# A change to a kernel

A Trainium2 kernel in raw Bass. Each change is traced through the code before it is run; then its result is given, and at the end why.

## The inputs

From the reference program:

~~~python
kernel_name = 'mk_xattn_ffn_d2_seqx_r4_91e8bc'
~~~

The reference program's inputs, by name, type and shape:

~~~text
x: float32 [4, 512, 512]
ctx_1024: float32 [4, 512, 256]
L0_xattn_in_proj_w: float32 [512, 256]
L0_xattn_conv_w: float32 [512, 1, 4]
L0_xattn_conv_b: float32 [512]
L0_xattn_x_proj_w: float32 [48, 512]
L0_xattn_dt_proj_w: float32 [512, 16]
L0_xattn_dt_proj_b: float32 [512]
L0_xattn_A_log: float32 [512, 16]
L0_xattn_D: float32 [512]
L0_ffn_Wr: float32 [512, 32]
L0_ffn_Wg: float32 [32, 512, 352]
L0_ffn_Wu: float32 [32, 512, 352]
L0_ffn_Wd: float32 [32, 352, 512]
L0_ffn_Wsg: float32 [512, 1408]
L0_ffn_Wsu: float32 [512, 1408]
L0_ffn_Wsd: float32 [1408, 512]
L0_ffn_Wse: float32 [512, 1]
L1_xattn_Wq: float32 [512, 512]
L1_xattn_bq: float32 [512]
L1_xattn_Wk: float32 [256, 512]
L1_xattn_bk: float32 [512]
L1_xattn_Wv: float32 [256, 512]
L1_xattn_bv: float32 [512]
L1_xattn_Wkv_dca: float32 [256, 1024]
L1_xattn_bkv_dca: float32 [1024]
L1_xattn_qn_w: float32 [32]
L1_xattn_qn_b: float32 [32]
L1_xattn_kn_w: float32 [32]
L1_xattn_kn_b: float32 [32]
L1_xattn_kn_dca_w: float32 [32]
L1_xattn_kn_dca_b: float32 [32]
L1_xattn_Wo: float32 [512, 512]
L1_xattn_bo: float32 [512]
L1_ffn_router_w: float32 [512, 32]
L1_ffn_router_bias: float32 [32]
L1_ffn_w_gate: float32 [32, 512, 256]
L1_ffn_w_up: float32 [32, 512, 256]
L1_ffn_w_down: float32 [32, 256, 512]
L1_ffn_sw_gate: float32 [512, 512]
L1_ffn_sw_up: float32 [512, 512]
L1_ffn_sw_down: float32 [512, 512]
~~~

## The kernel

This version passes the check below. Parts that the changes do not touch are left out, as marked.

~~~python
from contextlib import ExitStack
import numpy as np
import concourse.bass as bass
from concourse import mybir
F32 = mybir.dt.float32
BF16 = mybir.dt.bfloat16
I32 = mybir.dt.int32
ALU = mybir.AluOpType
ACT = mybir.ActivationFunctionType
AX_X = mybir.AxisListType.X
P = 128
B, S, H = 4, 512, 512
T = B * S
NT = T // P
TB = S // P
KH = H // P
# ... lines 17 to 21 left out
E = 32
# ... lines 23 to 27 left out
HALF = P // 2
# ... lines 29 to 37 left out
GROUPS_HELD = 6
# ... lines 39 to 49 left out
def bc(ap, axis, n):
    u = ap.unsqueeze(axis)
    shape = list(u.shape)
    shape[axis] = n
    return u.to_broadcast(shape)
def hold(eng, sem, value, held):
# ... lines 56 to 63 stand in the diff
        return self.ctx.enter_context(self.nc.psum_tensor(name, shape, F32))
    def sem(self, name):
        self.sems.append(self.nc.alloc_semaphore(name))
        return self.sems[-1]
    def sem0(self, name):
        self.from0.append(self.sem(name))
        return self.from0[-1]
    def adopt(self, sems):
        self.sems.extend(sems)
# ... lines 73 to 83 stand in the diff
    c["ones_bf"] = pl.sb("ones_bf", [P, P], BF16)
    c["before_bf"] = pl.sb("before_bf", [P, P], BF16)
    c["slot0"] = pl.sb("slot0", [P, E])
# ... lines 87 to 90 left out
    c["held"] = pl.sem("held")
    with ExitStack() as ctx, nc.Block() as block:
        own = lambda name, shape, dt=F32: ctx.enter_context(nc.sbuf_tensor(name, shape, dt))
# ... lines 94 to 97 left out
        def _(pool):
# ... lines 99 to 103 left out
            pool.iota(idx_i[:, :], [[CAP, E]], base=1, channel_multiplier=0).then_inc(filled, 1)
            pool.iota(tile_i[:, :], [[1, 3]], base=0, channel_multiplier=3).then_inc(filled, 1)
# ... lines 106 to 111 left out
        def _(dve):
# ... lines 113 to 115 left out
            dve.tensor_reduce(c["stack"][:, :], c["ident"][:, :].rearrange("p (q e) -> p e q", e=E), AX_X, ALU.add)\
               .then_inc(cast, 1)
            dve.tensor_copy(c["slot0"][:, :], idx_i[:, :]).then_inc(cast, 1)
# ... lines 119 to 126 stand in the diff
        w_in = pl.sb("w_in", [P, KC, H])
        w_xp = pl.sb("w_xp", [P, KH, XD])
        w_dt = pl.sb("w_dt", [RK, H])
# ... lines 130 to 146 left out
        w1 = pl.sb("w1", [P, TB, S])
        gate = pl.sb("gate", [P, TB, S])
# ... lines 149 to 154 left out
        ve = pl.sb("ve", [P, NT])
        rs = pl.sb("rs", [P, NT])
# ... lines 157 to 160 left out
        sem = {n: pl.sem0("m_" + n) for n in (
            "win", "weights", "xin", "ctxin", "pad", "aexp", "aneg", "diag", "inproj", "xpadc", "conv", "u", "xproj",
            "xdc", "bcout", "bcin0", "bcin1", "bcin2", "bcin3", "dtmm", "abs", "relu", "exp", "onep", "corr", "ln",
            "soft", "dtsum", "dt", "du", "dA", "dBu", "scan", "hc", "dterm", "sum", "stats", "ve", "rs", "nb", "gate", "yz",
            "tr", "xadd", "zfill", "tap", "tapped")}
        bcin = [sem[f"bcin{q}"] for q in range(RING)]
        n_zero = NSLOT0 // P
        flat = "p t s -> p (t s)"
        half = lambda h: slice(h * HB, (h + 1) * HB)
# ... lines 170 to 175 stand in the diff
                def context(b):
                    sp.dma_start(ctxT[:, :, :], I["ctxT"][:, b * S:(b + 1) * S].rearrange("(k p) n -> p k n", p=P))\
                      .then_inc(sem["ctxin"], 16)
# ... lines 179 to 190 left out
                sp.dma_start(w_in[:, :, :], I["in_projT"].rearrange("(k p) n -> p k n", p=P)).then_inc(sem["win"], 16)
# ... lines 192 to 213 left out
            def _(pool):
# ... lines 215 to 223 left out
                pool.wait_ge(sem["ve"], 1)
                pool.tensor_tensor(rs[:, :], ve[:, :], c["minus_half"][:, 0:NT], ALU.pow).then_inc(sem["rs"], 1)
# ... lines 226 to 240 left out
            def _(act):
# ... lines 242 to 262 left out
                def gates(b):
                    act.wait_ge(sem["nb"], 1)
                    act.wait_ge(sem["rs"], 1)
                    if b > 0:
                        act.wait_ge(sem["tr"], TB * b)
                    for t in range(TB):
                        j = b * TB + t
                        act.activation(gate[:, t, :], x[:, j, :], ACT.Silu, scale=rs[:, j:j + 1],
                                       bias=nb[:, j:j + 1]).then_inc(sem["gate"], 1)
# ... lines 272 to 291 left out
                def past_one(b):
                    for t in range(TB):
                        act.wait_ge(sem["exp"], TB * b + t + 1)
                        act.activation(w1[:, t, :], e1[:, t, :], ACT.Identity, bias=one[:, 0:1]).then_inc(sem["onep"], 1)
# ... lines 296 to 299 left out
                def added(b, ts):
                    for t in ts:
                        act.wait_ge(sem["tr"], TB * b + t + 1)
                        act.activation(x[:, b * TB + t, :], ps_w[:, t % 2, :], ACT.Copy).then_inc(sem["xadd"], 1)
# ... lines 304 to 358 left out
            def _(dve):
# ... lines 360 to 385 left out
                        dve.bn_stats(st[:, j, :], x[:, j, :]).then_inc(sem["stats"], 1)
                    dve.wait_ge(sem["stats"], NT)
                    for j in range(NT):
                        dve.bn_aggr(mv[:, j, :], st[:, j, :]).then_inc(sem["stats"], 1)
                    dve.wait_ge(sem["stats"], 2 * NT)
                    dve.tensor_scalar(ve[:, :], mv[:, :, 1], LN_EPS, None, ALU.add).then_inc(sem["ve"], 1)
                def offsets():
                    dve.wait_ge(sem["rs"], 1)
# ... lines 394 to 420 left out
                        dve.wait_ge(sem["gate"], TB * b + t + 1)
                        dve.wait_ge(sem["sum"], 2 * (NST * (b + 1) - 1) + t // HB + 1)
                        dve.tensor_tensor(gate[:, t, :], ps_y[:, t, :], gate[:, t, :], ALU.mult).then_inc(sem["yz"], 1)
                def added(b, ts):
                    for t in ts:
                        dve.wait_ge(sem["tr"], TB * b + t + 1)
                        xt = x[:, b * TB + t, :]
                        dve.tensor_tensor(xt, ps_w[:, t % 2, :], xt, ALU.add).then_inc(sem["xadd"], 1)
# ... lines 429 to 470 left out
            def _(pe):
# ... lines 472 to 478 left out
                            pe.wait_ge(sem["xadd"], TB * (b - 1))
# ... lines 480 to 515 left out
                def turned(b, ls):
                    for lt in ls:
                        pe.wait_ge(sem["yz"], TB * (b + 1))
                        if lt >= 2:
                            pe.wait_ge(sem["xadd"], TB * b + lt - 1)
                        elif b < B - 1:
                            pe.wait_ge(sem["dt"], TB * (b + 2))
                        else:
                            pe.wait_ge(sem["xadd"], TB * b)
# ... lines 525 to 534 left out
                        i.then_inc(sem["tr"], 1)
# ... lines 536 to 553 left out
                pe.wait_ge(sem["win"], 16)
# ... lines 555 to 590 left out
def select(dve, pause, step, ts, vals, m8, k, W, seg, gt, eq, cnt, cum):
    flat = "p t e -> p (t e)"
    at = slice(ts[0], ts[-1] + 1)
    gt, eq, cum, seg, cnt = gt[:, at, :], eq[:, at, :], cum[:, at, :], seg[:, at, :], cnt[:, at]
# ... lines 595 to 599 left out
    step(dve.tensor_tensor(gt, vals, kth, ALU.is_gt), wait=False)
    step(dve.tensor_tensor(eq, vals, kth, ALU.is_equal))
    step(dve.tensor_reduce(cnt, gt, AX_X, ALU.add), wait=False)
    step(dve.tensor_tensor_scan(cum.rearrange(flat), seg.rearrange(flat), eq.rearrange(flat), 0.0, ALU.mult, ALU.add))
# ... lines 604 to 607 left out
def write_slots(pool, D, route, n, reach):
# ... lines 609 to 612 left out
    pool.indirect_dma_start(D["xs1"][:, :], bass.IndirectOffsetOnAxis(route["scat"][:, t, k:k + 1], 0),
                            route["xn"][:, t, 0:H + 2 * K1 + 1], None, bounds_check=NSLOT1 - 1, oob_is_err=False)\
        .then_inc(written[n % LANES1], 16)
def route_stage(nc, c, I, D, x, L, route, ahead=None, out=None):
    K, FS = (K0, FS0) if L == 0 else (K1, FS1)
    FC = FS // P
    NR = E + 1 if L == 0 else E
    R = f"r{L}_"
    slots = D["xs0"] if L == 0 else D["xs1"]
    nslot = NSLOT0 if L == 0 else NSLOT1
# ... lines 623 to 630 stand in the diff
        wu = sb("wu", [P, KH, FS]) if L == 1 else route["wu"]
        wd = sb("wd", [P, FC, H])
        if L == 0:
            xn, xnT = route["xn"], route["xnT"]
        else:
            xn = route["xn"]
            xnT = sb("xnT", [P, B, KH, S])
        h = sb("h", [P, FC, S])
        sg = sb("sg", [P, 2, S])
        if L == 0:
            st = sb("st", [P, TB, 6])
            mv = sb("mv", [P, 2, TB, 2])
            ve = sb("ve", [P, 2, TB])
            rs = sb("rs", [P, 2, TB])
# ... lines 645 to 656 left out
        sel = sb("sel", [P, NT, E])
        hit = sb("hit", [P, TB, K, E])
        cum = hit[:, :, :, :].rearrange("p t k e -> p (t k) e")[:, 0:NT, :]
        pos = sb("pos", [P, NT, E])
# ... lines 661 to 664 left out
        gate = sb("gate", [P, NT])
        tk = sb("tk", [P, TB, K])
        token_i = sb("token_i", [P, NT], I32)
        seg = sb("seg", [P, NT, E])
        seg_t = sb("seg_t", [P, E, NT], BF16)
        few = seg[:, 0:2 * TB, :].rearrange("p (a t) e -> p a t e", a=2)
        if L == 1:
            bias = route["bias"]
            seg8 = sb("seg8", [P, NT, GR])
            sb_ = pos
# ... lines 675 to 692 left out
        lgT = [v[:, :, :].rearrange("p t e -> p (t e)") for v in (pos, sel)] if L == 0 else [sg[:, i, :] for i in range(2)]
        sem = {n: pl.sem(R + n) for n in (
            "win", "winfirst", "wdin", "wrin", "stats", "ve", "rs", "xn", "tr", "xnT", "logits", "lgT", "back", "lg", "centred", "score", "gate",
            "chain", "sel", "pos", "idx", "idx0", "g", "u", "sg", "h", "down", "xadd", "eid", "eidout", "iota", "ones", "seg", "xout", "ahead")}
        LANES = 4
        written = [pl.sem0(R + f"written{lane}") for lane in range(LANES)] if L == 0 else route["written"]
        tiled = "(k p) n -> p k n"
# ... lines 700 to 705 stand in the diff
            def _(sp):
                if L == 0:
                    sp.dma_start(wr[:, :, :], I["wr0"].rearrange(tiled, p=P)).then_inc(sem["wrin"], 16)
                for which, (f0, f1) in enumerate(parts):
                    for w, name in ((wg, "wsg"), (wu, "wsu")):
                        sp.dma_start(w[:, :, f0:f1], I[f"{name}{L}"][:, f0:f1].rearrange(tiled, p=P)).then_inc(win[which], 16)
                sp.dma_start(wd[:, :, :], I[f"wsd{L}"].rearrange(tiled, p=P)).then_inc(sem["wdin"], 16)
                if L == 0:
                    A, W, loads = route["A"], route["W"], [0]
                    def load(dst, src):
                        sp.dma_start(dst, src).then_inc(sem["ahead"], 16)
                        loads[0] += 1
                    for b in range(B):
                        sp.wait_ge(sem["xadd"], 1 + TB * (b + 1))
                        sp.dma_start(D["x0"][b * S:(b + 1) * S, :].rearrange("(t p) h -> p t h", p=P),
                                     x[:, b * TB:(b + 1) * TB, :]).then_inc(sem["xout"], 16)
                        if b == 0:
# ... lines 723 to 729 left out
                            sp.wait_ge(sem["xout"], 1 + 16)
                            load(A["wkd"], I["wkvd"][:, 0:H].rearrange(tiled, p=P))
                            load(A["wvd"], I["wkvd"][:, H:].rearrange(tiled, p=P))
                        if b == 1:
                            sp.wait_ge(sem["u"], 1 + 2 * FC)
                            load(A["wq"], I["wq"].rearrange(tiled, p=P))
                            sp.wait_ge(sem["xout"], 1 + 32)
# ... lines 737 to 740 left out
                        if b == 2:
# ... lines 742 to 746 left out
                            sp.wait_ge(sem["xout"], 1 + 48)
                            load(A["ctxT"], I["ctxT"][:, 0:S].rearrange(tiled, p=P))
                    sp.wait_ge(sem["xout"], 1 + 16 * B)
                    sp.wait_ge(sem["ahead"], 1 + 16 * loads[0])
                else:
# ... lines 752 to 754 left out
                    sp.wait_ge(sem["eid"], 1 + 1)
                    sp.dma_start(D["expert"].rearrange("(p a) o -> p (a o)", a=3), tei[:, :]).then_inc(sem["eidout"], 16)
                    for e in range(AHEAD):
                        expert_weights(sp, I, ahead, e, e, sem["ahead"])
                    for b in range(B):
                        sp.wait_ge(sem["xadd"], 1 + TB * (b + 1))
                        sp.dma_start(out[b * S:(b + 1) * S, :].rearrange("(t p) h -> p t h", p=P),
                                     x[:, b * TB:(b + 1) * TB, :]).then_inc(route["stored"], 16)
                    sp.wait_ge(sem["eidout"], 1 + 16)
                    sp.wait_ge(sem["ahead"], 1 + 48 * AHEAD)
            @block.gpsimd
            def _(pool):
                pool.memset(seg[:, :, :], 1.0).then_inc(sem["ones"], 1)
                pool.memset(seg_t[:, :, :], 1.0).then_inc(sem["ones"], 1)
                if L == 1:
                    pool.memset(seg8[:, :, :], 1.0).then_inc(sem["ones"], 1)
                pool.wait_ge(sem["ones"], 1 + 2 + L)
                pool.memset(seg[:, :, 0], 0.0).then_inc(sem["seg"], 1)
                pool.memset(seg_t[:, :, 0], 0.0).then_inc(sem["seg"], 1)
                if L == 1:
                    pool.memset(seg8[:, :, 0], 0.0).then_inc(sem["seg"], 1)
                pool.iota(token_i[:, :], [[P, NT]], base=1, channel_multiplier=1).then_inc(sem["iota"], 1)
                for b in range(B if L == 0 else 0):
                    pool.wait_ge(sem["ve"], 1 + b + 1)
                    pool.tensor_tensor(rs[:, b % 2, :], ve[:, b % 2, :], c["minus_half"][:, 0:TB], ALU.pow).then_inc(sem["rs"], 1)
                if L == 0:
                    for t in range(NT):
                        pool.wait_ge(sem["idx"], 1 + t // TB + 1)
# ... lines 783 to 791 left out
                else:
                    for n in range(EARLY):
                        if n < TB * K and n % K == 0:
                            pool.wait_ge(sem["idx0"], 1 + n // K + 1)
                        if n == TB * K:
                            pool.wait_ge(sem["idx"], 1 + B - 1)
                        write_slots(pool, D, route, n, 2)
            @block.scalar
            def _(act):
                def turned(b):
                    for t in range(b * TB, (b + 1) * TB):
                        act.wait_ge(sem["tr"], 1 + t + 1)
                        act.activation(xnT[:, b, :, (t % TB) * P:(t % TB + 1) * P],
                                       ps_t[:, t % 2, :].rearrange("p (k s) -> p k s", s=P), ACT.Copy).then_inc(sem["xnT"], 1)
                def row_logits(b):
                    act.wait_ge(sem["logits"], 1 + b + 1)
                    if b >= 2:
                        act.wait_ge(sem["back"], 1 + b - 1)
                    top = NR if L == 0 else P
                    act.activation(lgT[b % 2][0:top, :], ps_l[b % 2][0:top, :], ACT.Copy).then_inc(sem["lgT"], 1)
                def scores(b):
                    act.wait_ge(sem["back"], 1 + b + 1)
                    back = ps_l[b % 2][:, 0:TB * NR].rearrange("p (t e) -> p t e", e=NR)
                    if L == 0:
                        act.activation(lgs[:, b * TB:(b + 1) * TB, :], back, ACT.Copy).then_inc(sem["lg"], 1)
                    else:
                        act.activation(sc[:, b * TB:(b + 1) * TB, :], back, ACT.Sigmoid).then_inc(sem["lg"], 1)
                def gated(b, f):
# ... lines 820 to 825 left out
                    act.activation(sg[:, f % 2, :], ps_g[:, f % 2, :], ACT.Silu).then_inc(sem["sg"], 1)
# ... lines 827 to 837 left out
                    act.wait_ge(sem["lg"], 1 + B)
                    act.activation(gate[:, :], lgs[:, :, E], ACT.Sigmoid).then_inc(sem["gate"], 1)
                    act.wait_ge(sem["centred"], 1 + 1)
                    act.activation(sc[:, :, :], sc[:, :, :], ACT.Exp).then_inc(sem["score"], 1)
# ... lines 842 to 845 left out
            def _(dve):
                done = [0]
                def step(ins, wait=True):
                    ins.then_inc(sem["chain"], 1)
                    done[0] += 1
                    if wait:
                        dve.wait_ge(sem["chain"], 1 + done[0])
                    return ins
                def pause():
                    dve.sem_inc(c["held"], 1)
# ... lines 856 to 858 left out
                            dve.wait_ge(sem["stats"], 1 + 2 * TB * b)
                        dve.bn_stats(st[:, j, :], x[:, b * TB + j, :]).then_inc(sem["stats"], 1)
                    dve.wait_ge(sem["stats"], 1 + 2 * TB * b + TB)
                    for j in range(TB):
                        if b >= 2:
                            dve.wait_ge(sem["xn"], 1 + TB * (b - 1))
                        dve.bn_aggr(mv[:, b % 2, j, :], st[:, j, :]).then_inc(sem["stats"], 1)
                    dve.wait_ge(sem["stats"], 1 + 2 * TB * (b + 1))
                    if b >= 2:
                        dve.wait_ge(sem["rs"], 1 + b - 1)
                    dve.tensor_scalar(ve[:, b % 2, :], mv[:, b % 2, :, 1], LN_EPS, None, ALU.add).then_inc(sem["ve"], 1)
                def normalised(b):
                    if L == 0:
                        dve.wait_ge(sem["rs"], 1 + b + 1)
# ... lines 873 to 877 left out
                                          ALU.subtract, ALU.mult).then_inc(sem["xn"], 1)
                def product(b, f):
                    n = FC * b + f
                    dve.wait_ge(sem["sg"], 1 + n + 1)
                    dve.wait_ge(sem["u"], 1 + n + 1)
                    if f == 0:
                        dve.wait_ge(sem["down"], 1 + TB * b)
# ... lines 885 to 915 left out
                    dve.tensor_copy(xn[:, bt, H + K:H + 2 * K], ks).then_inc(sem["idx"], 1)
# ... lines 917 to 929 left out
                        dve.tensor_copy(xn[:, t, H + K:H + 2 * K], kt[:, 0:K]).then_inc(sem["idx0"], 1)
# ... lines 931 to 934 left out
                        dve.wait_ge(sem["down"], 1 + TB * b + j + 1)
# ... lines 936 to 938 left out
                                                     in1=xt, op0=ALU.mult, op1=ALU.add).then_inc(sem["xadd"], 1)
                        else:
                            dve.tensor_tensor(xt, ps_t[:, j % 2, :], xt, ALU.add).then_inc(sem["xadd"], 1)
# ... lines 942 to 950 left out
                    dve.wait_ge(sem["lg"], 1 + B)
                dve.wait_ge(sem["seg"], 1 + 2 + L)
                dve.wait_ge(sem["iota"], 1 + 1)
# ... lines 954 to 957 left out
                       .then_inc(sem["centred"], 1)
                    dve.wait_ge(sem["score"], 1 + 1)
# ... lines 960 to 964 left out
                        dve.wait_ge(sem["lg"], 1 + (half[-1] + 1) // TB)
# ... lines 966 to 985 left out
                chosen, so_far = (v[:, :, :].rearrange("p t e -> p (t e)") for v in (cum, eq))
# ... lines 987 to 991 left out
                dve.tensor_tensor(earlier[:, :, :], by_expert(so_far), sel[:, :, :], ALU.subtract).then_inc(sem["sel"], 1)
# ... lines 993 to 1000 left out
                dve.wait_ge(sem["pos"], 1 + 1)
# ... lines 1002 to 1024 left out
                    dve.tensor_copy(tei[:, :], te[:, :]).then_inc(sem["eid"], 1)
                if L == 0:
                    slots_of(0, base1, lambda: product(0, FIRST + 2))
                    dve.wait_ge(sem["gate"], 1 + 1)
# ... lines 1029 to 1046 left out
                else:
# ... lines 1048 to 1060 left out
                    held = tf[0:1, 0:GROUPS_HELD]
# ... lines 1062 to 1070 left out
            def _(pe):
                if L == 0:
                    pe.wait_ge(sem["wrin"], 1 + 16)
                def turn(b):
                    for t in range(b * TB, (b + 1) * TB):
                        pe.wait_ge(sem["xn"], 1 + t + 1)
                        if t >= 2:
                            pe.wait_ge(sem["xnT"], 1 + t - 1)
                        for k in range(KH):
                            i = pe.transpose(ps_t[:, t % 2, k * P:(k + 1) * P], xn[:, t, k * P:(k + 1) * P], c["ident"][:, :])
                        i.then_inc(sem["tr"], 1)
                def logits(b):
                    pe.wait_ge(sem["xnT"], 1 + TB * (b + 1))
                    if b >= 2:
                        pe.wait_ge(sem["lg"], 1 + b - 1)
# ... lines 1086 to 1091 left out
                    i.then_inc(sem["logits"], 1)
                def back(b):
                    pe.wait_ge(sem["lgT"], 1 + b + 1)
# ... lines 1095 to 1101 left out
                    i.then_inc(sem["back"], 1)
# ... lines 1103 to 1110 left out
                def positions():
                    pe.wait_ge(sem["sel"], 1 + 1)
                    pe.wait_ge(sem["lg"], 1 + B)
# ... lines 1114 to 1118 left out
                    i.then_inc(sem["pos"], 1)
                def down(b):
                    pe.wait_ge(sem["h"], 1 + FC * (b + 1))
                    for j in range(TB):
                        pe.wait_ge(sem["xadd"], 1 + (TB * b + j - 1 if j >= 2 else TB * b))
# ... lines 1124 to 1126 left out
                        i.then_inc(sem["down"], 1)
                for b in range(B):
# ... lines 1129 to 1134 left out
                    if b < FIRST:
                        if b == 0:
                            pe.wait_ge(win[0], 1 + 16 * 2)
                        chunk(0, b)
                back(B - 1)
                pe.wait_ge(sem["win"], 1 + 16 * 2)
# ... lines 1141 to 1144 left out
                pe.wait_ge(sem["wdin"], 1 + 16)
                down(0)
                for b in range(1, B):
                    for f in range(FC):
                        chunk(b, f)
                    down(b)
def attention_tiles(pl, xnT, x):
    a = {"xnT": xnT}
    flat = lambda b: xnT[:, b, :, :].rearrange("p k n -> p (k n)")
# ... lines 1154 to 1156 left out
    a["wq"] = xnT[:, 1, :, :]
    a["kd"] = flat(2)[:, 0:B * NG * ND].rearrange("p (b g n) -> p b g n", b=B, g=NG)
    a["dv"] = flat(2)[:, B * NG * ND:2 * B * NG * ND].rearrange("p (a g n) -> p a g n", a=2, g=NG)
    a["kT0"] = xnT[:, 3, :, :]
# ... lines 1161 to 1187 left out
def expert_stage0(nc, c, I, D, x, A, first, xs):
# ... lines 1189 to 1195 left out
    items = {1: [("K", 0)], 2: [("K", 1), ("KT", 0)], 3: [("K", 2), ("KT", 1)], 4: [("K", 3), ("KT", 2)],
             5: [("KD", 0), ("KT", 3)], 6: [("KDT", 0), ("VD", 0)], 7: [("VD", 1)]}
    number = {name: i for i, name in enumerate(n for t in sorted(items) for n in items[t])}
# ... lines 1199 to 1206 stand in the diff
        xsT = pl.sb("e0_xsT", [P, 2, KH, P])
        sg = pl.sb("e0_sg", [P, F0])
        h = pl.sb("e0_h", [P, 2, F0])
        hT = pl.sb("e0_hT", [P, 2, 3, P])
        yo = pl.sb("e0_yo", [P, RING, H])
# ... lines 1212 to 1215 left out
        which = pl.sb("e0_which", [P, 1])
# ... lines 1217 to 1220 left out
        dest = pl.sb("e0_dest", [P, RING, 1], I32)
# ... lines 1222 to 1236 left out
        sem = {n: pl.sem0("e0_" + n) for n in (
            "in0", "in1", "in2", "row0", "row1", "row2", "row3", "hin", "maskin", "tr", "xsT", "g", "u", "sg", "h", "htr", "hT",
            "down", "yo", "out", "preset", "iota", "named", "chosen", "rowed", "dest", "const", "ctxd", "meaned", "centred",
# ... lines 1240 to 1247 left out
        def landed(eng, name):
            eng.wait_ge(full[number[name] % 2], number[name] // 2 + 1)
        def emptied(ins, name):
# ... lines 1251 to 1256 stand in the diff
                def rows(t):
                    sp.dma_start(xs[:, t % XR, :], D["xs0"][t * P:(t + 1) * P, :]).then_inc(row_in[t % XR], 16)
                def fetch(t):
                    q = t % RING
                    if t >= RING:
                        sp.wait_ge(sem["down"], t - RING + 1)
                        sp.wait_ge(sem["dest"], t - RING + 1)
# ... lines 1264 to 1274 left out
            def _(pool):
                pool.iota(slot_i[:, :], [[P, TILES]], base=1, channel_multiplier=1).then_inc(sem["iota"], 1)
                pool.iota(spare_i[:, :], [[1, 1]], base=T + 1, channel_multiplier=1).then_inc(sem["iota"], 1)
# ... lines 1278 to 1283 left out
                pool.affine_select(out=which[:, :], in_=which[:, :], compare_op=ALU.is_ge, fill=0.0, base=-CAP,
                                   pattern=[[0, 1]], channel_multiplier=1).then_inc(sem["iota"], 1)
# ... lines 1286 to 1288 left out
                for i, (m, top, width, span) in enumerate(((mask_r, ND, HD, DCA), (mask_c, P, DCA, HD), (mask_b, P, HD, HD))):
# ... lines 1290 to 1292 left out
                def add(t):
                    pool.wait_ge(sem["yo"], t + 1)
                    if t > 0:
                        pool.wait_ge(sem["out"], 16 * t)
                    pool.indirect_dma_start(D["x0"][:, :], bass.IndirectOffsetOnAxis(dest[:, t % RING, 0:1], 0), yo[:, t % RING, :],
# ... lines 1298 to 1320 left out
            def _(act):
                def gate(t):
# ... lines 1323 to 1325 left out
                    act.activation(sg[:, :], ps_g[:, 0:F0], ACT.Silu).then_inc(sem["sg"], 1)
                def empty(t):
                    act.wait_ge(sem["down"], t + 1)
                    if t >= RING:
                        act.wait_ge(sem["out"], 16 * (t - RING + 1))
                    act.wait_ge(sem["chosen"], t + 1)
                    act.wait_ge(sem["dest"], t + 1)
                    act.activation(yo[:, t % RING, :], ps_o[:, t % 2, :], ACT.Copy, scale=wrow[:, t % RING, :]).then_inc(sem["yo"], 1)
# ... lines 1334 to 1365 left out
            def _(dve):
                def turned_rows(t):
                    dve.wait_ge(sem["tr"], t + 1)
                    if t >= 2:
                        dve.wait_ge(sem["u"], t - 1)
                    dve.tensor_copy(xsT[:, t % 2, :, :], ps_x[:, :].rearrange("p (k s) -> p k s", s=P)).then_inc(sem["xsT"], 1)
                def turned_hidden(t):
                    dve.wait_ge(sem["htr"], t + 1)
                    dve.tensor_copy(hT[:, t % 2, 0:2, :], ps_h[:, 0:2 * P].rearrange("p (c s) -> p c s", s=P))
                    dve.tensor_copy(hT[0:FR, t % 2, 2, :], ps_h[0:FR, 2 * P:3 * P]).then_inc(sem["hT"], 1)
                def product(t):
                    dve.wait_ge(sem["sg"], t + 1)
                    dve.wait_ge(sem["u"], t + 1)
                    dve.tensor_tensor(h[:, t % 2, :], ps_u[:, 0:F0], sg[:, :], ALU.mult).then_inc(sem["h"], 1)
# ... lines 1380 to 1385 left out
                        dve.wait_ge(sem["yo"], t - RING + 1)
# ... lines 1387 to 1392 left out
                    dve.tensor_reduce(wrow[:, q, :], mine[:, t % 2, :], AX_X, ALU.add).then_inc(sem["chosen"], 1)
# ... lines 1394 to 1396 left out
                    dve.tensor_tensor(dest[:, q, :], row_f[:, t % 2, :], which[:, :], ALU.add).then_inc(sem["dest"], 1)
                meant, centred = [0], [0]
# ... lines 1399 to 1401 left out
                        dve.wait_ge(sem["centred"], centred[0])
# ... lines 1403 to 1408 left out
                    dve.tensor_tensor(w, w, bc(m, 2, HD), ALU.subtract).then_inc(sem["centred"], 1)
# ... lines 1410 to 1455 left out
                dve.wait_ge(sem["iota"], 3)
                dve.tensor_copy(slot1[:, :], slot_i[:, :]).then_inc(sem["preset"], 1)
                dve.tensor_copy(spare1[:, :], spare_i[:, :]).then_inc(sem["preset"], 1)
                dve.wait_ge(sem["preset"], 2)
# ... lines 1460 to 1493 left out
            def _(pe):
                half = lambda z: slice(z * CAP, (z + 1) * CAP)
                ident = c["ident"]
                def turn_rows(t):
                    if t >= XR:
                        row_there(pe, t)
                    if t > 0:
                        pe.wait_ge(sem["xsT"], t)
                    for k in range(KH):
                        i = pe.transpose(ps_x[:, k * P:(k + 1) * P], row(t)[:, k:H:KH], ident[:, :])
                    i.then_inc(sem["tr"], 1)
                def up(t):
                    pe.wait_ge(sem["xsT"], t + 1)
# ... lines 1507 to 1509 left out
                    for ps, w, name in ((ps_g, "wg", "g"), (ps_u, "wu", "u")):
                        if t > 0:
                            pe.wait_ge(sem["sg"] if name == "g" else sem["h"], t)
# ... lines 1513 to 1518 left out
                def turn_hidden(t):
                    pe.wait_ge(sem["h"], t + 1)
                    if t > 0:
                        pe.wait_ge(sem["hT"], t)
                    for f, m in chunks:
                        i = pe.transpose(ps_h[0:m, f * P:(f + 1) * P], h[:, t % 2, f * P:f * P + m], ident[:, :])
                    i.then_inc(sem["htr"], 1)
                def down(t):
                    pe.wait_ge(sem["hT"], t + 1)
                    if t >= 2:
                        pe.wait_ge(sem["yo"], t - 1)
# ... lines 1530 to 1533 left out
                    i.then_inc(sem["down"], 1)
# ... lines 1535 to 1548 left out
                def key(j):
                    pe.wait_ge(sem["centred"], 2)
# ... lines 1551 to 1561 left out
                def dca_key():
                    pe.wait_ge(sem["centred"], 4)
# ... lines 1564 to 1568 left out
                for t in range(TILES):
# ... lines 1570 to 1584 left out
                    down(t)
def expert_weights(sp, I, W, e, s, sem):
    for a, name in ((0, "wg1"), (1, "wu1")):
        sp.dma_start(W["wgu"][:, s, :, a * F1:(a + 1) * F1], I[name][bass.ds(e, 1), :, :]
                     .rearrange("o (p k) f -> p (o k) f", k=KH)).then_inc(sem, 16)
    sp.dma_start(W["wd"][:, s, :, :], I["wd1"][bass.ds(e, 1), :, :]
# ... lines 1591 to 1598 stand in the diff
        PER = OUT // (2 * RING)
        ends, written, stored = route["ends"], route["written"], route["stored"]
        pl.adopt(written + [stored])
# ... lines 1602 to 1611 left out
        xsT = pl.sb("e1_xsT", [P, 2, KH, P])
        sg = pl.sb("e1_sg", [P, 2, F1])
        h = pl.sb("e1_h", [P, 2, F1])
        hT = pl.sb("e1_hT", [P, 2, NW, P])
        yo = pl.sb("e1_yo", [P, OUT, H])
        cgu = pl.sb("e1_cgu", [P, 2, KH, 2 * F1])
        cd = pl.sb("e1_cd", [P, 2, NW, H])
        ids = pl.sb("e1_ids", [1, 2 * NTILE1], I32)
# ... lines 1620 to 1623 left out
        apart = pl.sb("e1_apart", [1, 2 * NTILE1], I32)
        after_i = pl.sb("e1_afteri", [1, 2 * NTILE1], I32)
        after = pl.sb("e1_after", [1, 2 * NTILE1], I32)
# ... lines 1627 to 1632 left out
        dest = pl.sb("e1_dest", [HALF, OUT, 2], I32)
# ... lines 1634 to 1636 left out
        sem = {n: pl.sem("e1_" + n) for n in ("ids", "w0", "w1", "w2", "w3", "ready", "xsT", "gu", "sg", "h",
                                              "htr", "hT", "down", "yo", "added", "preset", "iota", "named", "chosen", "dest",
                                              "apart", "after", "cgu", "cd")}
# ... lines 1640 to 1644 left out
        ROUNDS = -(-NTILE1 // RING)
        LAST = NTILE1 - (ROUNDS - 1) * RING
        assert 1 < LAST <= RING
# ... lines 1648 to 1653 stand in the diff
            def _(sp):
                sp.dma_start(ids[0:1, :], D["expert"][0:2 * NTILE1, :].rearrange("n o -> o n")).then_inc(sem["ids"], 16)
                def announce(s, turn):
                    hold(sp, landed[s], 1 + 48 * (turn + (1 if s >= AHEAD else 0)), c["held"])
                    sp.sem_inc(sem["ready"], 1)
                def refill(e, q):
                    last = sp.value_load(ends[0:1, bass.ds(e, 1)], min_val=0, max_val=NTILE1)
                    hold(sp, sem["down"], 1 + last, c["held"])
# ... lines 1662 to 1673 left out
            def _(pool):
                pool.iota(slot_i[:, :], [[P, NTILE1]], base=1, channel_multiplier=1).then_inc(sem["iota"], 1)
                pool.iota(spare_i[:, :], [[HALF, 4]], base=T + 1, channel_multiplier=1).then_inc(sem["iota"], 1)
                pool.iota(after_i[:, :], [[32, NTILE1 // 2], [32, 2], [0, 2]], base=-32, channel_multiplier=0).then_inc(sem["iota"], 1)
                pool.iota(within_i[:, :], [[32, NTILE1 // 2], [0, 2]], base=0, channel_multiplier=0).then_inc(sem["iota"], 1)
# ... lines 1679 to 1683 left out
                pool.wait_ge(sem["after"], 1 + 2)
                def scatter(q, s):
                    pool.indirect_dma_start(out[:, :], bass.IndirectOffsetOnAxis(dest[:, q, s:s + 1], 0), yo[half(s), q, :], None,
                                            bounds_check=T + 2 * P - 1, oob_is_err=True, compute_op=ALU.add)\
                        .then_inc(out_of[q % 2], 16)
                def add(t, q, turn):
                    own, other = out_of[q % 2], out_of[1 - q % 2]
                    early = isinstance(turn, int) and turn == 0 and q < 3
                    own_before = 16 * OUT * turn + 32 * (q // 2)
                    others_before = 16 * OUT * turn + 32 * ((q + 1) // 2)
                    hold(pool, sem["yo"], 1 + t + 1, c["held"])
                    if early:
                        if q > 1:
                            hold(pool, own, own_before, c["held"])
                        if q > 0:
                            hold(pool, other, others_before, c["held"])
                    else:
                        apart_first = pool.value_load(after[0:1, bass.ds(2 * t, 1)], min_val=32, max_val=16 * NTILE1)
                        hold(pool, own, own_before, c["held"])
                        hold(pool, other, apart_first, c["held"])
                    if not (isinstance(turn, int) and turn == 0 and q < 2):
                        pool.sem_inc(sem["added"], 1)
                    scatter(q, 0)
                    if early:
                        hold(pool, own, own_before + 16, c["held"])
# ... lines 1709 to 1724 left out
            def _(act):
                def gate(t, q):
                    act.wait_ge(sem["gu"], 1 + t + 1)
                    act.wait_ge(sem["h"], 1 + t)
                    act.activation(sg[:, q % 2, :], ps_g[:, q % 2, 0:F1], ACT.Silu).then_inc(sem["sg"], 1)
                def empty(t, q, first=False):
                    act.wait_ge(sem["down"], 1 + t + 1)
                    if not first:
                        act.wait_ge(sem["added"], 1 + t - OUT + 1)
                    act.wait_ge(sem["dest"], 1 + t + 1)
                    act.activation(yo[:, q % OUT, :], ps_o[:, q % 2, :], ACT.Copy, scale=wrow[:, q % OUT, :])\
                       .then_inc(sem["yo"], 1)
# ... lines 1737 to 1746 left out
                def copied(t, q):
                    e = act.value_load(ids[0:1, bass.ds(2 * t + 1, 1)], min_val=0, max_val=E - 1)
                    hold(act, sem["ready"], 1 + e + 1, c["held"])
                    act.activation(cgu[:, q % 2, :, :], wgu[:, bass.ds(e % RING, 1), :, :].rearrange("p o k n -> p (o k) n"),
                                   ACT.Copy).then_inc(sem["cgu"], 1)
# ... lines 1752 to 1756 left out
                def reload(t, q):
# ... lines 1758 to 1760 left out
                    if place == RING - 2 and not (known and group + 2 >= GROUPS):
                        hold(act, sem["xsT"], 1 + t + 2, c["held"])
# ... lines 1763 to 1769 left out
                    if place == 1 and not (known and group + 1 >= GROUPS):
                        hold(act, sem["dest"], 1 + t - 1, c["held"])
# ... lines 1772 to 1775 left out
                act.wait_ge(sem["ids"], 1 + 16)
# ... lines 1777 to 1812 left out
            def _(dve):
# ... lines 1814 to 1817 left out
                        dve.wait_ge(sem["gu"], 1 + t - 1)
                    part = slice(q % RING * NQ, (q % RING + 1) * NQ)
                    dve.transpose(xsT[:, q % 2, :, :].rearrange("p k (s j) -> p k s j", j=DQ),
                                  xs[:, q // RING % 2, part, :].rearrange("p s (i k) -> p k s i", k=KH)).then_inc(sem["xsT"], 1)
                def turned_hidden(t, q):
                    dve.wait_ge(sem["htr"], 1 + t + 1)
                    dve.tensor_copy(hT[:, q % 2, :, :], ps_h[:, q % 2, 0:NW * P].rearrange("p (c s) -> p c s", s=P))\
                       .then_inc(sem["hT"], 1)
                def product(t, q):
                    dve.wait_ge(sem["sg"], 1 + t + 1)
# ... lines 1828 to 1830 left out
                    hold(dve, sem["ready"], 1 + e + 1, c["held"])
                    if not (isinstance(t, int) and t < 2):
                        dve.wait_ge(sem["down"], 1 + t - 1)
                    dve.tensor_copy(cd[:, q % 2, :, :], wd[:, bass.ds(e % RING, 1), :, :].rearrange("p o k n -> p (o k) n"))\
                       .then_inc(sem["cd"], 1)
                def addressed(t, q, n):
# ... lines 1837 to 1841 left out
                        dve.wait_ge(sem["yo"], 1 + t - OUT + 1)
                        dve.wait_ge(sem["added"], 1 + t - OUT + 1)
# ... lines 1844 to 1849 left out
                    dve.tensor_reduce(wrow[:, q, :], mine[:, q % 2, :], AX_X, ALU.add).then_inc(sem["chosen"], 1)
                    dve.scalar_tensor_tensor(out=dest[:, q, :], in0=pad[:, q % 2, :], scalar=-1.0, in1=word,
                                             op0=ALU.add, op1=ALU.add).then_inc(sem["dest"], 1)
# ... lines 1853 to 1863 left out
                dve.wait_ge(sem["iota"], 1 + 4)
                dve.tensor_copy(slot1[:, :], slot_i[:, :]).then_inc(sem["preset"], 1)
                dve.tensor_copy(spare1[:, :], spare_i[:, :]).then_inc(sem["preset"], 1)
                dve.wait_ge(sem["ids"], 1 + 16)
                dve.tensor_tensor(apart[:, 1:], ids[:, 1:], ids[:, 0:2 * NTILE1 - 1], ALU.not_equal).then_inc(sem["apart"], 1)
                dve.wait_ge(sem["apart"], 1 + 1)
                dve.scalar_tensor_tensor(out=after[:, 1:], in0=apart[:, 1:], scalar=32.0, in1=after_i[:, 1:],
                                         op0=ALU.mult, op1=ALU.add).then_inc(sem["after"], 1)
                dve.scalar_tensor_tensor(out=within[:, :], in0=apart[:, 1::2], scalar=16.0, in1=within_i[:, :],
                                         op0=ALU.mult, op1=ALU.add).then_inc(sem["after"], 1)
                dve.wait_ge(sem["preset"], 1 + 2)
# ... lines 1875 to 1882 left out
            def _(pe):
                def expert_of(t):
                    e = pe.value_load(ids[0:1, bass.ds(2 * t, 1)], min_val=0, max_val=E - 1)
                    hold(pe, sem["ready"], 1 + e + 1, c["held"])
                    return e
                def up(t, q, e):
                    pe.wait_ge(sem["xsT"], 1 + t + 1)
                    pe.wait_ge(sem["cgu"], 1 + t + 1)
# ... lines 1891 to 1895 left out
                    j.then_inc(sem["gu"], 1)
                def turn_hidden(t, q):
# ... lines 1898 to 1903 left out
                    j.then_inc(sem["htr"], 1)
                def down(t, q, first=False):
                    e = pe.value_load(ids[0:1, bass.ds(2 * t, 1)], min_val=0, max_val=E - 1)
                    pe.wait_ge(sem["hT"], 1 + t + 1)
                    pe.wait_ge(sem["cd"], 1 + t + 1)
                    if not first:
                        pe.wait_ge(sem["yo"], 1 + t - 1)
# ... lines 1911 to 1915 left out
                    j.then_inc(sem["down"], 1)
                def a_round(i, first=False, last=False):
                    for q in range(LAST if last else RING):
# ... lines 1919 to 1923 left out
                        if not (first and q == 0):
                            down(t - 1, q + RING - 1, first and q == 1)
                pe.wait_ge(sem["ids"], 1 + 16)
# ... lines 1927 to 1931 left out
                down(NTILE1 - 1, LAST - 1)
def attention_stage(nc, c, I, D, x, A, ln1, wr1, bias1):
# ... lines 1934 to 1964 left out
    number = {name: i for i, name in enumerate(order)}
    head_order = [n for n in order if n[0] in ("K", "Q")]
    head_no = {name: i for i, name in enumerate(head_order)}
# ... lines 1968 to 1971 left out
        if i + LEAD < NU:
            pairs += [(1, i + LEAD, z) for z in range(2)]
    pair_no = {name: r for r, name in enumerate(pairs)}
# ... lines 1975 to 1982 stand in the diff
        wo = sb("wo", [P, KH, H])
        bo = sb("bo", [P, H])
# ... lines 1985 to 1989 left out
        xn = sb("xn", [P, 2, H])
        xnT = sb("xnT", [P, 2, KH, P])
        st = sb("st", [P, TB, 6])
        mv = sb("mv", [P, 2, TB, 2])
        ve = sb("ve", [P, TB])
        rs = sb("rs", [P, 2, TB])
# ... lines 1996 to 2013 left out
        sem = {n: pl.sem0("a_" + n) for n in (
            "win", "wvin", "ctx0", "ctx1", "summed", "meaned", "vefirst", "rsfirst",
            "stats", "ve", "rs", "xn", "full0", "full1", "free0", "free1", "cent", "sq", "var", "root", "rstd", "hn",
# ... lines 2017 to 2026 left out
        def landed(eng, name):
            eng.wait_ge(full[number[name] % 2], number[name] // 2 + 1)
        def emptied(ins, name):
            ins.then_inc(free[number[name] % 2], 1)
        def taken(eng, name):
# ... lines 2032 to 2037 stand in the diff
                def context(b):
                    sp.dma_start(ctxT[:, b % 2, :, :], I["ctxT"][:, b * S:(b + 1) * S].rearrange("(k p) n -> p k n", p=P))\
# ... lines 2040 to 2052 left out
                sp.dma_start(bv2[:, :, :], I["bvcols"].rearrange("p (a g) -> p a g", a=2)).then_inc(sem["win"], 16)
                sp.dma_start(wo[:, :, :], I["wo"].rearrange(tiled, p=P)).then_inc(sem["win"], 16)
                sp.dma_start(bo[:, :], I["bo"].to_broadcast([P, H])).then_inc(sem["win"], 16)
# ... lines 2056 to 2070 left out
            def _(pool):
                def token_scale(b):
                    if b == 0:
                        for h in range(2):
                            two = slice(2 * h, 2 * h + 2)
                            pool.wait_ge(sem["vefirst"], h + 1)
                            pool.tensor_tensor(rs[:, 0, two], ve[:, two], c["minus_half"][:, 0:2], ALU.pow).then_inc(sem["rsfirst"], 1)
                        return
                    pool.wait_ge(sem["ve"], b)
                    pool.tensor_tensor(rs[:, b % 2, :], ve[:, :], c["minus_half"][:, 0:TB], ALU.pow).then_inc(sem["rs"], 1)
# ... lines 2081 to 2089 left out
                def biased(b):
                    pool.wait_ge(sem["win"], 16 * 3)
                    pool.wait_ge(sem["xn"], TB * (b + 1))
# ... lines 2093 to 2572 left out
            def _(pe):
# ... lines 2574 to 2833 left out
                weigh(B - 1, 3)
                weigh_d(B - 1, 3)
                for j in range(TB):
# ... lines 2837 to 2849 stand in the diff
        scat0 = pl.sb("scat0", [P, NT, K0], I32)
        ln1 = pl.sb("ln1", [P, NT, 3])
# ... lines 2852 to 2862 stand in the diff
                xs0 = wide[:, NT * XW:NT * XW + ROWS0 * XW].rearrange("p (t w) -> p t w", t=ROWS0)
                route0 = {"scat": scat0, "xnT": xnT0, "A": A, "W": first, "xs": xs0,
                          "wg": wide[:, 0:KH * FS0].rearrange("p (k n) -> p k n", k=KH),
                          "wu": wide[:, KH * FS0:].rearrange("p (k n) -> p k n", k=KH),
                          "xn": tile0[:, :].rearrange("p (t w) -> p t w", t=NT)}
# ... lines 2868 to 2873 left out
        if upto >= 5:
            route1 = {"ln": ln1, "wr": wr1, "bias": bias1, "scat": pl.sb("scat1", [P, NT, K1], I32), "ends": pl.sb("ends", [1, 1 + E], I32),
                      "xn": pl.sb("r1_xn", [P, NT, H + 2 * K1 + 2]), "rows_held": pl.sb("rows_held", [1, GROUPS_HELD], I32),
                      "written": [pl.sem(f"r1_written{lane}") for lane in range(LANES1)], "stored": pl.sem("r1_stored")}
            W = {"wgu": pl.sb("e1_wgu", [P, RING1, KH, 2 * F1]), "wd": pl.sb("e1_wd", [P, RING1, F1 // P, H])}
# ... lines 2879 to 2884 stand in the diff
            @block.sync
            def _(sp):
                sp.dma_start(out[0:T, :].rearrange("(t p) h -> p t h", p=P), x[:, :, :]).then_inc(stored, 16)
# ... lines 2888 to 2924 left out
~~~

## The check

Each version is built for the chip and then run in the instruction-level simulator with its race detector on. The run must end, and the outputs must be finite and agree with the reference within bounds. A version can fail by a data race, a semaphore race, a deadlock, NaN or inf, wrong values, a read of memory that it has not written, or a refusal by the build. The simulator fills memory that was never written with NaN and refuses most reads of bytes that still belong to an earlier tile.

## Change 1, to the kernel above

~~~diff
--- before.py
+++ after.py
@@ -56,8 +56,8 @@
     eng.wait_ge(sem, value)
     eng.sem_inc(held, 1)
 class Pools:
-    def __init__(self, nc, ctx):
-        self.nc, self.ctx, self.sems, self.from0 = nc, ctx, [], []
+    def __init__(self, nc, ctx, c):
+        self.nc, self.ctx, self.c, self.sems, self.from0 = nc, ctx, c, [], []
     def sb(self, name, shape, dt=F32):
         return self.ctx.enter_context(self.nc.sbuf_tensor(name, shape, dt))
     def ps(self, name, shape):
@@ -73,11 +73,13 @@
         self.from0.extend(sems)
     def start_at_one(self):
         for i, s in enumerate(s for s in self.sems if s not in self.from0):
-            (self.nc.gpsimd, self.nc.vector, self.nc.scalar, self.nc.sync)[i % 4].sem_inc(s, 1)
-        self.nc.all_engine_barrier()
-    def clear(self):
-        self.nc.clear_and_free_semaphores(self.sems)
-        self.nc.all_engine_barrier()
+            (self.nc.gpsimd, self.nc.tensor)[i % 2].sem_inc(s, 1)
+    def leave(self):
+        self.c["left"].extend(self.sems)
+    def begin(self):
+        if self.c["left"]:
+            self.nc.clear_and_free_semaphores(list(self.c["left"]))
+            self.c["left"].clear()
 def constants(nc, pl, c):
     c["ident"] = pl.sb("ident", [P, P])
     c["zeros"] = pl.sb("zeros", [P, P])
@@ -119,8 +121,8 @@
             dve.tensor_copy(c["tile_no"][:, :], tile_i[:, :]).then_inc(cast, 1)
 def mamba_stage(nc, pl0, c, I, D, x):
     with ExitStack() as ctx:
-        pl = Pools(nc, ctx)
-        ctx.callback(pl.clear)
+        pl = Pools(nc, ctx, c)
+        ctx.callback(pl.leave)
         RING = 4
         HB = TB // 2
         N_IT = B * NST
@@ -170,6 +172,7 @@
         FILLS = (T + P) // P + 1 + n_zero
         def convolved(b, t):
             return t + 1 if b == 0 else TB * b - HB + t + 1
+        pl.begin()
         with nc.Block() as block:
             @block.sync
             def _(sp):
@@ -623,8 +626,8 @@
     scat = route["scat"]
     XU = H + 2 * K + 1
     with ExitStack() as ctx:
-        pl = Pools(nc, ctx)
-        ctx.callback(pl.clear)
+        pl = Pools(nc, ctx, c)
+        ctx.callback(pl.leave)
         sb = lambda n, shape, dt=F32: pl.sb(R + n, shape, dt)
         wr = sb("wr", [P, KH, NR]) if L == 0 else route["wr"]
         wg = sb("wg", [P, KH, FS]) if L == 1 else route["wg"]
@@ -700,6 +703,7 @@
         FIRST = 3 if L == 0 else 0
         parts = ((0, FIRST * P), (FIRST * P, FS)) if L == 0 else ((0, FS),)
         win = (sem["winfirst"], sem["win"]) if L == 0 else (sem["win"],)
+        pl.begin()
         pl.start_at_one()
         with nc.Block() as block:
             @block.sync
@@ -1199,8 +1203,8 @@
     heads = [("K", 0), ("K", 1), ("K", 2), ("K", 3), ("KD", 0)]
     head_no = {name: i for i, name in enumerate(heads)}
     with ExitStack() as ctx:
-        pl = Pools(nc, ctx)
-        ctx.callback(pl.clear)
+        pl = Pools(nc, ctx, c)
+        ctx.callback(pl.leave)
         W = first + [tile_views(pl.sb("e0_w2", [P, NT * XW]))]
         row = lambda t: A["row0"] if t == 0 else xs[:, t % XR, :]
         row_there = lambda eng, t: eng.wait_ge(row_in[t % XR], 16 * (t // XR))
@@ -1251,6 +1255,7 @@
             ins.then_inc(free[number[name] % 2], 1)
         def taken(eng, name):
             eng.wait_ge(free[number[name] % 2], number[name] // 2 + 1)
+        pl.begin()
         with nc.Block() as block:
             @block.sync
             def _(sp):
@@ -1591,8 +1596,8 @@
                  .rearrange("o (p c) n -> p (o c) n", c=F1 // P)).then_inc(sem, 16)
 def expert_stage1(nc, c, I, D, x, route, W, out):
     with ExitStack() as ctx:
-        pl = Pools(nc, ctx)
-        ctx.callback(pl.clear)
+        pl = Pools(nc, ctx, c)
+        ctx.callback(pl.leave)
         NW = F1 // P
         RING = RING1
         OUT = 4 * RING
@@ -1648,6 +1653,7 @@
         TURNS = -(-NTILE1 // OUT)
         REST = NTILE1 - (TURNS - 1) * OUT
         assert 1 < REST <= OUT and NTILE1 % RING == 0 and OUT % 2 == 0
+        pl.begin()
         pl.start_at_one()
         with nc.Block() as block:
             @block.sync
@@ -1975,8 +1981,8 @@
     def keys_in(a):
         return P if a < TB - 1 else KT
     with ExitStack() as ctx:
-        pl = Pools(nc, ctx)
-        ctx.callback(pl.clear)
+        pl = Pools(nc, ctx, c)
+        ctx.callback(pl.leave)
         sb = lambda n, shape, dt=F32: pl.sb("a_" + n, shape, dt)
         HR = 3
         wv = sb("wv", [P, KC, H])
@@ -2032,6 +2038,7 @@
             eng.wait_ge(free[number[name] % 2], number[name] // 2 + 1)
         def pair_bank(which, i, z):
             return 2 * (pair_no[which, i, z] % 3)
+        pl.begin()
         with nc.Block() as block:
             @block.sync
             def _(sp):
@@ -2837,13 +2844,13 @@
                     out_project(B - 1, j)
 def program(nc, I, out, upto=9):
     with ExitStack() as ctx:
-        pl = Pools(nc, ctx)
+        c = {"left": []}
+        pl = Pools(nc, ctx, c)
         D = {"bc": nc.dram_tensor("bc_rows", (B * 2 * NST, S), F32).ap(),
              "xs0": nc.dram_tensor("slots_in0", (NSLOT0, XW), F32).ap(),
              "xs1": nc.dram_tensor("slots_in1", (NSLOT1, XW), F32).ap(),
              "x0": nc.dram_tensor("x_after0", (2 * (T + P), H), F32).ap(),
              "expert": nc.dram_tensor("tile_expert", (3 * P, 1), I32).ap()}
-        c = {}
         x = pl.sb("x_resid", [P, NT, H])
         constants(nc, pl, c)
         mamba_stage(nc, pl, c, I, D, x)
@@ -2852,11 +2859,11 @@
         wr1 = pl.sb("wr1", [P, KH, E])
         bias1 = pl.sb("bias1", [P, E])
         with ExitStack() as held:
-            shared = Pools(nc, held)
+            shared = Pools(nc, held, c)
             xnT0 = shared.sb("r0_xnT", [P, B, KH, S])
             A = attention_tiles(shared, xnT0, x)
             with ExitStack() as early:
-                held0 = Pools(nc, early)
+                held0 = Pools(nc, early, c)
                 tile0 = held0.sb("e0_w0", [P, NT * XW])
                 wide = held0.sb("r0_wgu", [P, 2 * KH * FS0])
                 first = [tile_views(tile0), tile_views(wide[:, 0:NT * XW])]
@@ -2879,6 +2886,8 @@
             route_stage(nc, c, I, D, x, 1, route1, W, out)
         if upto >= 6:
             expert_stage1(nc, c, I, D, x, route1, W, out)
+            pl.begin()
+            nc.all_engine_barrier()
             return
         stored = pl.sem("stored")
         with nc.Block() as block:
~~~

### Trace

1. Hunks in order.
 - `Pools.__init__` takes `c`.
 - `start_at_one` spreads its increments over `(self.nc.gpsimd, self.nc.tensor)[i % 2]` instead of four engines and loses its `all_engine_barrier`.
 - `clear` becomes `leave`, which appends to `c["left"]`. `begin` clears and frees that list, with no barrier.
 - Five stages (mamba, route, expert 0, expert 1, attention) get `Pools(nc, ctx, c)`, `ctx.callback(pl.leave)` and `pl.begin()` before their Block.
 - `program` makes `c = {"left": []}` first and passes it to `shared` and `held0`. After expert 1 it calls `pl.begin()` and a barrier.
 - No tile, bank, shape or index changes.

2. Python plumbing. Is every `Pools(...)` call given three arguments? The five stages, `program`, `shared` and `held0` all are in the diff. `c["left"]` exists before `constants` fills the rest of `c`, and the second `c = {}` is removed. `begin` passes a copy, `list(...)`, before `.clear()`, so the list is not emptied underneath the call. Closed.

3. Can a freed number be used while it is still dirty? Stage N runs `leave` on exit. Stage N+1 allocates its own `sem` dictionary while N's numbers are still held, and only then calls `begin`. N's numbers can therefore go to stage N+2 at the earliest, with stage N+1's whole Block between. Closed.

4. Does holding two stages' semaphores exceed the chip? The Trainium skill's overview gives 256 per NeuronCore. Mamba names 47, route 35 plus 4 lanes, expert 1 about 24 plus lanes. Attention's and expert 0's lists are partly left out, so no total can be formed. Two neighbours of this size do not point to a shortage.

5. Is the clear ordered with the old stage's waits? The former `clear` also issued `clear_and_free_semaphores` before its barrier, directly after the Block. The order against old waits thus rests on the Block's exit, which this change leaves alone. The removed barrier stood on the other side, between the clear and the next stage. The cleared numbers are not named in the next stage, so no wait there sees the clear. Adopted `written` and `stored` enter `left` only through expert 1 and are cleared by the final `begin`, with a barrier after it. Closed.

6. The base of one. Formerly every `sem_inc(s, 1)` preceded a barrier, so every `1 + n` wait began from a settled 1. Now the pool and PE queues hold increments that nothing orders with SP, ACT or DVE entering their blocks. The overview page of the Trainium skill says the engines have separate streams that meet only through semaphores. The question for each semaphore is whether a wait for `1 + n` can be met by `n + 1` producer increments with the base still missing.

7. Who gives each base in the route stage? `written` is in `from0` or in route 1 is not in `pl.sems`, so the dictionary order decides, unless an unprinted line adds a semaphore first. Even places fall to pool: win 0, wdin 2, stats 4, rs 6, tr 8, logits 10, back 12, sel 18, idx 20, g 22, sg 24, down 26, iota 30, seg 32. Odd places fall to PE: winfirst, wrin, ve 5, xn 7, xnT 9, lgT, lg 13, chain 17, pos, u, h, xadd 27, ones 31, xout 33.

8. Waits for a full total are safe. `wrin` needs 17 from one 16 and the base. `win` needs 33 from two DMAs and the base. `ones` needs 1+2+L, which is all there is. `chain` is waited on by its own producer at exactly `1 + done[0]`, so every increment so far and the base are needed. `stats` for b = 0 needs 1+4 from four `bn_stats` and the base. A late base only delays these.

9. Route 0, pool's bases. `normalised(b)` on DVE waits `sem["rs"], 1 + b + 1`, and `rs` is raised by the pool's `tensor_tensor` inside the block, behind the pool's own base increments. `xn`, then `tr` on PE, then everything after therefore follow pool's bases. For `tr` the ACT wait at t = 0 has base 1 plus PE's first increment: PE may already have raised two, but the base is known to be in. Closed for L = 0.

10. Route 0, PE's bases. PE waits on `xn` and `xnT` itself, after its own increments, so those are in order. `ve` is different: the wait is on pool, `pool.wait_ge(sem["ve"], 1 + b + 1)`, the producer is DVE and the base is PE's. DVE's statistics for b = 1 carry only a `stats` wait, as the `rs` guard begins at `b >= 2`. But pool first waits for `ones` at its full total, whose base PE gives after that of `ve`, so at pool's first wait of 2 the base of `ve` is in.

11. Route 1, the same chain. `normalised` guards its `rs` wait with `if L == 0:`, and pool raises `rs` only `for b in range(B if L == 0 else 0)`. Nothing printed makes DVE's first `xn` increments wait for pool; `dve.wait_ge(sem["seg"], 1 + 2 + L)` comes after the `normalised(b)` calls. So `xn` rises through DVE with no pool order in it.

12. Following that on PE in route 1: `turn(0)` waits `xn` at 2 and then at 3. Only `t >= 2` waits for `xnT`. So the transposes for t = 0 and t = 1 both raise `tr` with no answer from ACT. ACT's first wait is `act.wait_ge(sem["tr"], 1 + t + 1)`, value 2. With the base in, 2 is base plus t = 0. With pool late, 2 is t = 0 plus t = 1. Pool is also the engine that may still be busy issuing earlier increments, and nothing orders its `sem_inc(tr)` before ACT's wait.

13. Does that harm data? When the base is missing, the producer has gone one further than required, so ACT reads finished PSUM. The base is one and never lost, so neither a hang nor an early read follows. The fault is of the semaphore alone: one wait can be met by different sets of increments, and an increment of pool is unordered with that wait.

14. Expert 1, briefly. DVE waits `sem["iota"], 1 + 4`, which needs pool's in-block iotas, so pool's bases are behind what DVE then produces; PE's first `up` waits on `xsT`. Bases from PE for semaphores that ACT or DVE raise and PE consumes are in PE's order. `written` is adopted and gets its one as before, against DMAs whose waits are left out. Nothing further is decided there.

15. Weighing. The deferred clear, the names and the allocation order hold. The removed barrier in `start_at_one` leaves the base increments unordered, certain by printed lines for `tr` in route 1 unless an unprinted wait on pool precedes DVE's first `xn`. A detector that follows increment order would report a wait that different increments can meet. The doubt is whether the Block's entry or a left-out line supplies the order. The forecast is a semaphore race.

Verdict before the run: it fails with a semaphore race (chance of passing: 42 in 100).

### Result

The version failed with a semaphore race.

~~~text
SemaphoreRace: Activation (I-12084) waits for semaphore $117 r1_tr >= 2, which can be met by Pool (I-11706) (incremented it to 1), PE (I-12649) (incremented it to 2) and also by PE (I-12649) (incremented it to 2), PE (I-12654) (incremented it to 3): on hardware the wait may pass after either.
~~~

## Trying a fix

Step 12 found this fault. Pool (I-11706) gives the base of `$117 r1_tr`; PE (I-12649) and PE (I-12654) are the first two `tr` increments; Activation (I-12084) waits for 2. The barrier removed from `start_at_one` must return, which also covers route 0 and expert 1.

~~~diff
--- before.py
+++ after.py
@@ -75,4 +75,5 @@
         for i, s in enumerate(s for s in self.sems if s not in self.from0):
             (self.nc.gpsimd, self.nc.tensor)[i % 2].sem_inc(s, 1)
+        self.nc.all_engine_barrier()
     def leave(self):
         self.c["left"].extend(self.sems)
~~~

With the barrier after the loop, every base precedes all waits and increments of the stage's Block, so `tr` at 2 means the base and one PE increment. The late clear, the two issuing engines and the absence of a barrier in `begin` all stay. The remaining risk is a second race, between a late clear and the reuse of its number two stages on. The Block between them likely orders that, so a pass is expected. Chance of passing: 88 in 100.

The patched version passed the check.

The run confirms that the restored barrier cures the race; the patched version was not run on a chip. It adds more order than needed, and the cause's "must return" is too strong: a base of `tr` issued by PE would be ordered too. The patch gives up one barrier removal, for routes and expert 1. The forecast's "likely" on number reuse guesses at the Block's exit.

## Why change 1 failed

The message names a wait that different sets of increments can meet. An increment that a wait for at least a count did not count is safe if it is ordered after the wait, or after the increments that the wait counted. Here PE (I-12654) follows PE (I-12649) in PE's queue, but it is ordered neither after the wait nor after the base from Pool (I-11706). Before the change, `all_engine_barrier()` at the end of `start_at_one` settled every 1 before the Block.

For this wait the code suggests that only the checker objects. With the base late, PE has finished transpose 1 as well as 0, the Trainium skill's TensorE page has matmuls complete in program order, and t = 2 still waits for ACT.

The trace in hindsight. The forecast was right, and by the real cause. Step 12 decided it, and step 13's view of the data agrees with the code.

Step 14 is false in one clause: `written` does not get a one, since `adopt` puts it in `from0`, which `start_at_one` skips, and no printed line gives it a base. The forecast does not rest on this. Step 14 is also incomplete: `ready` is at odd place 5, so PE likely gave its base, while SP raises it with `sp.sem_inc(sem["ready"], 1)` and ACT and DVE wait on it. That is a likely second race, which no run showed; the barrier in the patched version covers it.

Step 4's total stayed open; no shortage was reported. The deferred clear of steps 3 and 5 stands in the patched version.

To carry over. When a barrier after semaphore initial increments is removed, check for each semaphore that the base comes from the same queue as its later increments, or that the base is otherwise ordered before those increments or before the wait, or that the producer cannot run one increment past what the wait needs while the base may still be missing.
